# A change to a kernel

A Trainium2 kernel in raw Bass. Each change is traced through the code before it is run; then its result is given, and at the end why.

## The inputs

From the reference program:

~~~python
kernel_name = 'mk_audio_tower_d1_tok_audfeat768_r4_532d23'
~~~

The reference program's inputs, by name, type and shape:

~~~text
x: float32 [64, 1, 16384]
L0_tok_W1: float32 [192, 128]
L0_tok_W2: float32 [192, 192]
L0_tok_b2: float32 [192]
L0_attn_memory: float32 [8, 192]
L0_attn_Wq: float32 [192, 192]
L0_attn_bq: float32 [192]
L0_attn_Wk: float32 [192, 192]
L0_attn_bk: float32 [192]
L0_attn_Wv: float32 [192, 192]
L0_attn_bv: float32 [192]
L0_attn_Wo: float32 [192, 192]
L0_attn_bo: float32 [192]
L0_ffn_w_router: float32 [192, 8]
L0_ffn_wi: float32 [8, 192, 768]
L0_ffn_wo: float32 [8, 768, 192]
~~~

## The kernel

This version passes the check below. Parts that the changes do not touch are left out, as marked.

~~~python
from contextlib import ExitStack
import concourse.bass as bass
from concourse import mybir
F32 = mybir.dt.float32
F32R = mybir.dt.float32r
BF16 = mybir.dt.bfloat16
I32 = mybir.dt.int32
U32 = mybir.dt.uint32
ALU = mybir.AluOpType
ACT = mybir.ActivationFunctionType
AX = mybir.AxisListType
B, L = 64, 16384
PATCH, HOP = 128, 64
NP = (L - PATCH) // HOP + 1
D = 192
DH = D // 2
MEM = 8
NK = NP + MEM
KW = NK + 1
E, F = 8, 768
G = 16
SPG = B // G
S = SPG * NP
C = int(2 * 1.25 * S / E)
TPG = 2 * SPG
J = 3
CP = C // J
CPP = 112
# ... lines 29 to 41 stand in the diff
        ident = both.enter_context(nc.sbuf_tensor("ident", [128, 128], F32))
        with ExitStack() as ctx:
            attention(nc, ctx, x, W1, W2, b2, memory, Wq, bq, Wk, bk, Wv, bv, Wo, bo, Wr,
                      routes, ident, h2_dram, xs_dram, ys_dram)
        with ExitStack() as ctx:
            experts(nc, ctx, wi, wo, routes, ident, h2_dram, xs_dram, ys_dram, out)
def wait(eng, sem, value):
    if isinstance(value, int) and value <= 0:
        return
    eng.wait_ge(sem, value)
def settle(eng, passed):
    eng.sem_inc(passed, 1)
def attention(nc, ctx, x, W1, W2, b2, memory, Wq, bq, Wk, bk, Wv, bv, Wo, bo, Wr,
              routes, ident, h2_dram, xs_dram, ys_dram):
    def sb(name, shape, dt=F32):
        return ctx.enter_context(nc.sbuf_tensor(name, shape, dt))
    def psum(name, shape):
        return ctx.enter_context(nc.psum_tensor(name, shape, F32))
    def sem(name):
        return ctx.enter_context(nc.semaphore(name))
# ... lines 62 to 67 left out
    bias_sb = sb("bias_sb", [DH, 3, 2])
    bo_sb = sb("bo_sb", [128, D])
# ... lines 70 to 81 stand in the diff
    h = sb("h", [128, 4, 2, D])
    c = sb("c", [128, 2, D])
    cT = [sb(f"cT_{p}", [128, 2, 2, KW], F32R) for p in ("hi", "lo")]
# ... lines 85 to 98 stand in the diff
    rtotal = sb("rtotal", [128, 2])
    ps_h = psum("ps_h", [128, 512])
# ... lines 101 to 104 left out
    ps_p = psum("ps_p", [128, 4, 256])
    ps_x = ps_h[:, 0:256]
    ps_lg = ps_c[:, 0, 0:2 * E]
    ps_o = ps_p[:].rearrange("p k n -> p (k n)")[:, 0:2 * D].rearrange("p (k d) -> p k d", k=2)
    loads = sem("setup_loads")
    zeroed = sem("slots_zeroed")
# ... lines 111 to 114 left out
    split_hi = sem("folded_split_hi")
    split_lo = sem("folded_split_lo")
# ... lines 117 to 119 left out
    patch_tr = sem("patch_transposed")
    patch_hi = sem("patchT_hi_ready")
    patch_lo = sem("patchT_lo_ready")
    h_mm = sem("tokens_made")
# ... lines 124 to 131 stand in the diff
    cT_lo = sem("cT_lo_ready")
    q_mm = sem("q_made")
    q_hi = sem("q_hi_ready")
    q_lo = sem("q_lo_ready")
    v_mm = sem("v_made")
    v_hi = sem("v_hi_ready")
    v_lo = sem("v_lo_ready")
    s_mm = sem("scores_made")
# ... lines 140 to 145 stand in the diff
    pv_mm = sem("attended_made")
    rt_ready = sem("rtotal_ready")
    h2_ready = sem("h2_ready")
# ... lines 149 to 156 stand in the diff
    lg_mm = sem("logits_made")
    lg_kept = sem("logits_kept")
    dve_passed = sem("vector_waits_passed")
    sp_passed = sem("sync_waits_passed")
    pool_passed = sem("gpsimd_waits_passed")
# ... lines 162 to 178 left out
    def _(sp):
# ... lines 180 to 185 left out
        with nc.allow_non_contiguous_dma(reason="small vectors, once"):
            for i, b in enumerate((bq, bk, bv)):
                sp.dma_start(bias_sb[:, i, :], b.rearrange("(t p) -> p t", t=2)).then_inc(loads, 16)
            for t in range(2):
                sp.dma_start(memT[0:DH, t, :], memory[:, t * DH:(t + 1) * DH].rearrange("m p -> p m")).then_inc(loads, 16)
        sp.dma_start(bo_sb[DH:DH + 1, :], bo.rearrange("(a d) -> a d", a=1)).then_inc(loads, 16)
        sp.dma_start(b2_sb[:], b2.rearrange("(a d) -> a d", a=1).to_broadcast([128, D])).then_inc(loads, 16)
        sp.wait_ge(pool_set, 2)
# ... lines 194 to 200 stand in the diff
                if not (isinstance(t, int) and t < 2):
                    sp.wait_ge(patch_tr, t - 1)
                for k in range(2):
                    n = 127 if k and isinstance(t, int) and t == B - 1 else 128
                    src = windows(x, t, k * 128, n)
                    settle(sp, sp_passed)
                    sp.dma_start(patches[0:n, j % 2, k, :], src).then_inc(x_loaded[j % 2], 16)
            if live(3):
                sp.wait_ge(h2_ready, t - 2)
# ... lines 210 to 225 left out
        sp.wait_ge(zeroed, 2 * 16 * (2 * ROWS // 256))
    @block.gpsimd
    def _(pool):
        pool.memset(ident[:], 0.0).then_inc(pool_set, 1)
        pool.memset(zero_sb[:], 0.0).then_inc(pool_set, 1)
        pool.wait_ge(pool_set, 1)
        pool.affine_select(out=ident[:], in_=ident[:], compare_op=ALU.not_equal, fill=1.0, base=0,
                           pattern=[[-1, 128]], channel_multiplier=1).then_inc(pool_set, 1)
        pool.memset(half[:], -0.5).then_inc(pool_set, 1)
        pool.memset(probs[:], 0.0).then_inc(pool_set, 1)
# ... lines 236 to 268 stand in the diff
        act.wait_ge(weights_tr, 2)
        act.activation(w2T[:], ps_h[0:DH, 0:2 * D].rearrange("p (t d) -> p t d", t=2), ACT.Copy).then_inc(weights_cp, 1)
        act.activation(wqkvT[0][:, :, 0:D], ps_v[0:DH, 0:2 * D].rearrange("p (t d) -> p t d", t=2),
                       ACT.Copy).then_inc(weights_cp, 1)
        act.wait_ge(folded, 3)
        act.activation(w21[0][:], ps_q[:, 0, 0:D], ACT.Copy).then_inc(split_hi, 1)
        for k in range(2):
            n = DH + k
            act.activation(qk[0][0:n, k, 0:D + 1], ps_s[0:n, k, 0:D + 1], ACT.Copy).then_inc(split_hi, 1)
        act.wait_ge(split_lo, 4)
# ... lines 279 to 298 stand in the diff
                act.wait_ge(c_tr, n + 1)
                wait(act, s_mm, n - 1)
                act.activation(cT[0][0:DH, r, :, 0:NP], ps_c[0:DH, :, 0:NP], ACT.Copy).then_inc(cT_hi, 1)
            if live(2):
                n = t - 2
                act.wait_ge(npeak_ready, n + 1)
                wait(act, p_tr, n)
                wait(act, rt_ready, n - 1)
                for k in range(2):
                    ins = act.activation(probs[:, k, 0:NK], ps_s[:, k, 0:NK], ACT.Exp, bias=npeak[:, k:k + 1],
                                         scale=SCALE, accum_out=total[:, j % 2, k:k + 1])
                ins.then_inc(exp_done, 1)
            if live(1):
                n = t - 1
                r = (j - 1) % 2
# ... lines 314 to 321 stand in the diff
                n = t - 4
# ... lines 323 to 328 stand in the diff
        dve.wait_ge(weights_tr, 4)
        for i in range(1, 3):
            src = ps_q if i == 1 else ps_c
# ... lines 332 to 337 left out
        for k in range(2):
# ... lines 339 to 348 stand in the diff
        dve.wait_ge(split_lo, 2)
        for r in range(2):
            dve.tensor_tensor(cT[1][0:DH, r, :, NP:NK], memT[0:DH, :, :],
                              cT[0][0:DH, r, :, NP:NK].bitcast(F32), ALU.subtract)
        dve.wait_ge(folded, 4)
        dve.tensor_copy(vo_sb[0:DH, 0, :], ps_h[0:DH, 0:D])
        dve.tensor_copy(vo_sb[0:DH + 1, 1, :], ps_v[0:DH + 1, 0:D]).then_inc(split_lo, 1)
        dve.wait_ge(split_lo, 3)
        dve.tensor_tensor(vo_sb[DH:DH + 1, 1, :], vo_sb[DH:DH + 1, 1, :], bo_sb[DH:DH + 1, :],
                          ALU.add).then_inc(split_lo, 1)
        dve.wait_ge(split_hi, 3)
        dve.tensor_tensor(w21[1][:], ps_q[:, 0, 0:D], w21[0][:].bitcast(F32), ALU.subtract)
        for k in range(2):
            n = DH + k
            dve.tensor_tensor(qk[1][0:n, k, 0:D + 1], ps_s[0:n, k, 0:D + 1],
                              qk[0][0:n, k, 0:D + 1].bitcast(F32), ALU.subtract)
        dve.wait_ge(split_hi, 5)
        for k in range(2):
# ... lines 367 to 374 stand in the diff
                ins = dve.bn_stats(stats[:, which, k, :], src[:, k, :])
            ins.then_inc(st_ready, 1)
            dve.wait_ge(st_ready, n + 1)
            settle(dve, dve_passed)
            for k in range(2):
                ins = dve.bn_aggr(mv[:, which, k, :], stats[:, which, k, :])
            ins.then_inc(mv_ready, 1)
        def low(dst, src, hi, hi_ready, lo_ready, n):
            dve.wait_ge(hi_ready, n + 1)
# ... lines 384 to 393 stand in the diff
            if live(2):
                n = t - 2
                dve.wait_ge(s_mm, n + 1)
                dve.tensor_reduce(peak[:], ps_s[:, :, 0:NK], AX.X, ALU.max).then_inc(peak_ready, 1)
# ... lines 398 to 403 stand in the diff
                dve.wait_ge(exp_done, n + 1)
                dve.reciprocal(rtotal[:], total[:, r, :]).then_inc(rt_ready, 1)
                dve.wait_ge(rt_ready, n + 1)
# ... lines 407 to 439 stand in the diff
                kept = routes[:, bass.ds(n * 20, 20)].rearrange("p (k r) -> p k r", k=2)
                dve.tensor_copy(kept[:, :, 0:E], ps_lg.rearrange("p (k e) -> p k e", k=2)).then_inc(lg_kept, 1)
        all_iterations(dve, body)
    @block.tensor
    def _(pe):
        pe.wait_ge(loads, 16 * (NLOADS - 1))
        pe.wait_ge(pool_set, 6)
        for w, bank in ((w2_sb, ps_h), (wqkv_sb[0], ps_v), (wqkv_sb[1], ps_q), (wqkv_sb[2], ps_c)):
            for k in range(2):
                for i in range(2):
                    dst = bank[0:DH, k * D + i * DH:k * D + (i + 1) * DH] if bank in (ps_h, ps_v) \
# ... lines 451 to 463 left out
        for i in range(2):
            n = DH + i
            for k in range(2):
                ins = pe.matmul((ps_v if i else ps_h)[0:n, 0:D], wqkvT[2][:, k, i * DH:i * DH + n], wo_sb[:, k, :],
                                start=(k == 0), stop=(k == 1))
        ins.then_inc(folded, 1)
# ... lines 470 to 499 stand in the diff
                wait(pe, h_ready, n)
# ... lines 501 to 506 stand in the diff
                wait(pe, lg_kept, n - 3)
# ... lines 508 to 510 left out
                ins.then_inc(c_tr, 1)
            if live(2):
# ... lines 513 to 515 left out
                wait(pe, exp_done, n)
                for k in range(2):
                    ins = product(ps_s[:, k, 0:KW],
# ... lines 519 to 536 stand in the diff
                for k in range(2):
                    ins = product(ps_h[:, k * D:(k + 1) * D],
# ... lines 539 to 544 stand in the diff
                pe.wait_ge(cT_lo, n + 1)
                wait(pe, q_lo, n)
# ... lines 547 to 552 left out
            if live(4):
                n = t - 4
                pe.wait_ge(c2_ready, n + 1)
# ... lines 556 to 583 left out
def experts(nc, ctx, wi, wo, routes, ident, h2_dram, xs_dram, ys_dram, out):
    def sb(name, shape, dt=F32):
        return ctx.enter_context(nc.sbuf_tensor(name, shape, dt))
    def psum(name, shape):
        return ctx.enter_context(nc.psum_tensor(name, shape, F32))
    def sem(name):
# ... lines 590 to 603 stand in the diff
    toksum = sb("toksum", [128, TPG])
    top = sb("top", [128, TPG, 8])
    topi = sb("topi", [128, TPG, 8], U32)
# ... lines 607 to 620 left out
    before = sb("before", [128, 128], BF16)
    ones = sb("ones", [128, 128], BF16)
    which = sb("which", [128, TPG, E])
# ... lines 624 to 626 left out
    raw_main = area[:, 0:F]
    raw_rest = area[:, F:2 * F]
# ... lines 629 to 631 left out
    ps_x = psum("ps_xT", [128, 2, 512])
    ps_h = psum("ps_hid", [128, 3, 512])
    ps_y = psum("ps_y", [128, 2, 512])
    ps_r = psum("ps_route", [128, 2, 256])
    consts = sem("consts_set")
# ... lines 637 to 642 stand in the diff
    x_lo = sem("xT_lo_ready")
    h_mm = sem("hidden_made")
# ... lines 645 to 652 left out
    exp_done = sem("route_exp_done")
    mask_ready = sem("mask_ready")
# ... lines 655 to 660 stand in the diff
    back_in = sem("back_in")
# ... lines 662 to 667 left out
    pool_passed = sem("gpsimd_passed")
# ... lines 669 to 678 left out
    def _(sp):
        def load_x(g, e):
# ... lines 681 to 684 left out
            first = (g % 2) * ROWS + e * SLOTS
            settle(sp, sp_passed)
            sp.dma_start(xrow[:, e % 2, :, :].rearrange("p j d -> p (j d)"),
                         xs_dram[bass.ds(first, SLOTS), :].rearrange("(p j) d -> p (j d)", j=J)) \
                .then_inc(x_in[e % 2], 16)
# ... lines 690 to 706 stand in the diff
        load_x(0, 0)
        load_x(0, 1)
        def body(g, prev, cur, nxt):
            if nxt:
                load_send(g + 1)
            if prev:
                if isinstance(g, int):
                    wait(sp, w_lo, E)
                else:
                    sp.wait_ge(w_lo, E)
                wait(sp, out_done, (g - 1) * (16 * 3 * SPG))
# ... lines 718 to 720 left out
            for e in range(E):
                if cur:
# ... lines 723 to 734 left out
                    first = (g % 2) * ROWS + e * SLOTS
# ... lines 736 to 738 left out
                if prev and e in STORES:
                    for s in STORES[e]:
# ... lines 741 to 745 left out
                        for lo, hi in ((0, 112), (112, 127)):
                            sp.dma_start(out[bass.ds(b, 1), 128 + lo:128 + hi, :].rearrange("b p d -> p (b d)"),
                                         back[lo:hi, 2 * s + 1, :]).then_inc(out_done, 16)
        all_groups(sp, body)
        sp.wait_ge(out_done, G * 16 * 3 * SPG)
    @block.gpsimd
    def _(pool):
        n = [0]
        def mark(ins):
            n[0] += 1
            ins.then_inc(consts, 1)
        mark(pool.memset(before[:], 1.0))
# ... lines 758 to 767 stand in the diff
        mark(pool.memset(ring[:], float(ROWS)))
        for s in scan:
            mark(pool.memset(s[:, 0:9, :], 0.0))
        pool.wait_ge(consts, n[0])
        mark(pool.affine_select(out=before[:], in_=before[:], compare_op=ALU.is_gt, fill=0.0, base=0,
                                pattern=[[1, 128]], channel_multiplier=-1))
        oddfar = far[:].rearrange("p k (s o) -> p k s o", o=2)[:, :, :, 1]
        mark(pool.affine_select(out=oddfar, in_=oddfar, compare_op=ALU.is_gt, fill=2 * FAR, base=127,
                                pattern=[[0, 2], [0, SPG]], channel_multiplier=-1))
        mark(pool.tensor_copy(which[:].rearrange("p t e -> p (t e)"), whichi[:]))
        pool.wait_ge(consts, n[0])
        oddwhich = which[:].rearrange("p (s o) e -> p s o e", o=2)[:, :, 1, :]
        mark(pool.affine_select(out=oddwhich, in_=oddwhich, compare_op=ALU.is_gt, fill=100.0, base=127,
                                pattern=[[0, SPG], [0, E]], channel_multiplier=-1))
        assert n[0] == NCONSTS
# ... lines 783 to 796 stand in the diff
            settle(pool, pool_passed)
            for t in range(TPG):
# ... lines 799 to 803 left out
        def fetch(g, t):
# ... lines 805 to 809 left out
            if t >= 4 or not (isinstance(g, int) and g == 0):
                pool.wait_ge(comb, g * TPG + (t - 3))
# ... lines 812 to 834 left out
        all_groups(pool, body)
# ... lines 836 to 851 stand in the diff
        high_weights(0)
        exponentials(0)
        act.wait_ge(consts, NCONSTS)
        high_x(0, 0)
        def body(g, prev, cur, nxt):
            for e in range(E):
                if cur:
                    wait(act, y_mm, g * (2 * E) + 2 * e)
                    for f in range(FT):
                        act.wait_ge(h_mm, g * (FT * E) + (FT * e + f + 1))
                        act.activation(hid[0][:, f, :], ps_h[:, f % 3, 0:C], ACT.Relu).then_inc(h_hi, 1)
# ... lines 863 to 871 left out
                    act.activation(yrow[0:CP, e % 2, 2, :], ps_y[0:CP, 1, 0:D], ACT.Copy).then_inc(y_act, 1)
                if nxt and e == 0:
                    exponentials(g + 1)
# ... lines 875 to 886 stand in the diff
            ins.then_inc(route, 1)
# ... lines 888 to 891 left out
        def route_logits(g):
            step(g, 1, dve.tensor_copy(rt[:].rearrange("p t r -> p (t r)"), routes[:, bass.ds(g * 80, 80)]))
            step(g, 2, dve.tensor_reduce(tokmax[:], rt[:, :, 0:E], AX.X, ALU.max))
            step(g, 3, dve.tensor_tensor(expo[:], rt[:, :, 0:E], spread(tokmax[:], E), ALU.subtract), True)
        def normed(g, tiles):
# ... lines 897 to 904 stand in the diff
            step(g, 4, dve.tensor_reduce(toksum[:], expo[:], AX.X, ALU.add))
            step(g, 5, dve.reciprocal(toksum[:], toksum[:]), True)
            for t in range(TPG):
# ... lines 908 to 918 left out
        def route_slots(g):
# ... lines 920 to 922 left out
            for i, d in enumerate((1, 2, 4, 8)):
                src, dst = scan[i % 2], scan[1 - i % 2]
# ... lines 925 to 940 left out
            dve.tensor_tensor(ret_new[:, 1, :].bitcast(F32), gate[:].rearrange("p k t -> p (k t)"), ok[:],
                              ALU.mult).then_inc(route, 1)
            dve.scalar_tensor_tensor(send_idx[:], slot[:], ring[:, 0:1], miss[:], ALU.add, ALU.add) \
                .then_inc(idx_ready, 1)
        def add_expert(g, t):
# ... lines 946 to 949 left out
            for k, done in ((0, comb_half), (1, comb)):
                i = k * TPG + t
                dve.scalar_tensor_tensor(back[:, t, :], got[:, t % 4, k, :], ret_use[:, 1, i:i + 1].bitcast(F32),
                                         back[:, t, :], ALU.mult, ALU.add).then_inc(done, 1)
                dve.wait_ge(done, g * TPG + (t + 1))
        dve.wait_ge(consts, NCONSTS)
        route_logits(0)
# ... lines 957 to 962 stand in the diff
                dve.tensor_copy(ret_use[:], ret_mid[:]).then_inc(use_ready, 1)
# ... lines 964 to 968 left out
            for e in range(E):
                if cur:
                    for f in range(FT):
# ... lines 972 to 977 stand in the diff
                        low_x(g + 1, 0)
                    dve.wait_ge(y_mm, g * (2 * E) + (2 * e + 1))
                    if not (isinstance(g, int) and g == 0 and e < 2):
                        dve.wait_ge(y_out[e % 2], g * (16 * E // 2) + 16 * (e // 2))
                    dve.tensor_copy(yrow[0:CP, e % 2, 0:2, :].rearrange("p j d -> p (j d)"),
                                    ps_y[0:CP, 0, 0:2 * D]).then_inc(y_dve, 1)
                if nxt:
# ... lines 985 to 987 left out
                    if e == 1:
                        route_choice(g + 1)
                        normed(g + 1, range(4, 8)).then_inc(send_ready, 1)
# ... lines 991 to 997 left out
    def _(pe):
        pe.wait_ge(consts, NCONSTS)
        PASSES = ((0, 0), (0, 1), (1, 0))
        def transpose_x(g, e):
# ... lines 1002 to 1011 stand in the diff
            m = mask[:].rearrange("p k t e -> p (k t e)")
# ... lines 1013 to 1016 left out
        def body(g, prev, cur, nxt):
            if not cur:
                return
            for e in range(E):
                first = isinstance(g, int) and g == 0
# ... lines 1022 to 1036 stand in the diff
                elif nxt:
                    transpose_x(g + 1, 0)
                if not (first and e == 0):
# ... lines 1040 to 1048 left out
                    if j:
                        ins.then_inc(y_mm, 1)
# ... lines 1051 to 1057 stand in the diff
        'L0_attn_bk', 'L0_attn_Wv', 'L0_attn_bv', 'L0_attn_Wo', 'L0_attn_bo', 'L0_ffn_w_router', 'L0_ffn_wi',
        'L0_ffn_wo']
# ... lines 1060 to 1073 left out
~~~

## The check

Each version is built for the chip and then run in the instruction-level simulator with its race detector on. The run must end, and the outputs must be finite and agree with the reference within bounds. A version can fail by a data race, a semaphore race, a deadlock, NaN or inf, wrong values, a read of memory that it has not written, or a refusal by the build. The simulator fills memory that was never written with NaN and refuses most reads of bytes that still belong to an earlier tile. The race detector takes semaphore waits and drains, with what follows from them, as order. Queue order serves between TensorE's matmuls and transposes, except in the row-tile case below; on another engine it does not order a compute instruction's write after an earlier compute instruction's read, whatever the distance. It also counts as data races, when nothing orders them, two engines on one PSUM bank and 32-partition quadrant, reads included; two matmuls from different row tiles of one tiling mode into one bank and quadrant; and two Pool instructions in which different Q7 cores both read or both write the same 16 partitions, the cores being counted from each operand's start partition. A wait on an engine's compute instruction covers its earlier compute instructions. Most reads of SBUF or PSUM bytes last written under another tensor's name are refused, padding included.

## Change 1, to the kernel above

~~~diff
--- before.py
+++ after.py
@@ -29,13 +29,14 @@
 SLOTS = CPP * J
 ROWS = E * SLOTS
 FT = F // 128
+DW = 256
 SCALE = float(D) ** -0.5
 EPS = 1e-5
 FAR = float(1 << 20)
 LAGS = 4
 def audio_tower(nc, x, W1, W2, b2, memory, Wq, bq, Wk, bk, Wv, bv, Wo, bo, Wr, wi, wo, out):
     h2_dram = nc.dram_tensor("h2_scratch", (B, 2, 128, D), F32, kind="Internal").ap()
-    xs_dram = nc.dram_tensor("slots_in", (2 * ROWS, D), F32, kind="Internal").ap()
+    xs_dram = nc.dram_tensor("slots_in", (2 * ROWS, DW), F32, kind="Internal").ap()
     ys_dram = nc.dram_tensor("slots_out", (2 * ROWS, D), F32, kind="Internal").ap()
     with ExitStack() as both:
         routes = both.enter_context(nc.sbuf_tensor("routes", [128, B * 20], F32))
@@ -70,12 +71,13 @@
     b2_sb = sb("b2_sb", [128, D])
     wr_sb = sb("wr_sb", [DH, 2, E])
     memT = sb("memT", [128, 2, MEM])
-    zero_sb = sb("zero_sb", [128, 2 * D])
+    zero_sb = sb("zero_sb", [128, 2 * DW])
     vo_sb = sb("vo_sb", [128, 2, D])
     w21 = [sb(f"w21_{p}", [128, D], F32R) for p in ("hi", "lo")]
     qk = [sb(f"qk_{p}", [128, 2, D + 1], F32R) for p in ("hi", "lo")]
     vo = [sb(f"vo_{p}", [128, 2, D], F32R) for p in ("hi", "lo")]
-    vmem = [sb(f"vmem_{p}", [128, D], F32R) for p in ("hi", "lo")]
+    vmem = sb("vmem", [128, D], F32R)
+    mem3 = sb("mem3", [128, 2, 128])
     half = sb("half", [128, 2])
     patches = sb("patches", [128, 2, 2, PATCH])
     patchT = [sb(f"patchT_{p}", [128, 256], F32R) for p in ("hi", "lo")]
@@ -85,14 +87,15 @@
     qT = [sb(f"qT_{p}", [128, 2, 2, 256], F32R) for p in ("hi", "lo")]
     v = [sb(f"v_{p}", [128, 2, 2, D], F32R) for p in ("hi", "lo")]
     probs = sb("probs", [128, 2, 384])
-    probsT = [sb(f"probsT_{p}", [128, 3, 256], F32R) for p in ("hi", "lo")]
+    probsT = [sb(f"probsT_{p}", [128, n, 256], F32R) for p, n in (("hi", 3), ("lo", 2))]
     h2 = sb("h2", [128, 2, 2, D])
     c2 = sb("c2", [128, 2, D])
     c2T = sb("c2T", [DH, 2, 256])
     stats = sb("stats", [128, 2, 2, 6])
     mv = sb("mv", [128, 2, 2, 2])
     vare = sb("vare", [128, 2, 2])
-    rstd = sb("rstd", [128, 2, 2])
+    nmean = sb("nmean", [128, 2, 2])
+    scales = sb("scales", [128, 2, 2, 2])
     peak = sb("peak", [128, 2])
     npeak = sb("npeak", [128, 2])
     total = sb("total", [128, 2, 2])
@@ -124,8 +127,7 @@
     h_ready = sem("tokens_ready")
     st1 = sem("stats1_ready")
     mv1 = sem("mean_var1_ready")
-    ve1 = sem("var_eps1_ready")
-    rs1 = sem("rstd1_ready")
+    sc1 = sem("scales1_steps")
     c_ready = sem("c_ready")
     c_tr = sem("c_transposed")
     cT_hi = sem("cT_hi_ready")
@@ -140,6 +142,7 @@
     peak_ready = sem("peak_ready")
     npeak_ready = sem("npeak_ready")
     exp_done = sem("exp_done")
+    mem_twice = sem("memory_probs_copied")
     p_tr = sem("probs_transposed")
     pT_hi = sem("probsT_hi_ready")
     pT_lo = sem("probsT_lo_ready")
@@ -149,8 +152,8 @@
     h2_stored = [sem(f"h2_stored_{i}") for i in range(2)]
     st2 = sem("stats2_ready")
     mv2 = sem("mean_var2_ready")
-    ve2 = sem("var_eps2_ready")
-    rs2 = sem("rstd2_ready")
+    sc2 = sem("scales2_steps")
+    sc_kept = sem("scales_kept")
     c2_ready = sem("c2_ready")
     c2_tr = sem("c2_transposed")
     c2T_ready = sem("c2T_ready")
@@ -194,7 +197,7 @@
         for slots in (xs_dram, ys_dram):
             flat = slots.rearrange("(n p r) d -> n p (r d)", p=128, r=2)
             for n in range(2 * ROWS // 256):
-                sp.dma_start(flat[n], zero_sb[:]).then_inc(zeroed, 16)
+                sp.dma_start(flat[n], zero_sb[:, 0:flat.shape[2]]).then_inc(zeroed, 16)
         def body(g, j, live):
             t = g * 4 + j
             if live(0):
@@ -236,33 +239,35 @@
         pool.wait_ge(pool_set, 5)
         pool.memset(memT[DH:DH + 1, :, :], 1.0).then_inc(pool_set, 1)
         pool.wait_ge(pool_set, 6)
-        def norm(n, which, mv_ready, ve_ready, rs_ready):
+        def norm(n, which, mv_ready, done, applied):
             pool.wait_ge(mv_ready, n + 1)
+            wait(pool, applied, n)
             settle(pool, pool_passed)
-            pool.tensor_scalar(vare[:, which, :], mv[:, which, :, 1], EPS, None, ALU.add).then_inc(ve_ready, 1)
-            pool.wait_ge(ve_ready, n + 1)
-            pool.tensor_tensor(rstd[:, which, :], vare[:, which, :], half[:], ALU.pow).then_inc(rs_ready, 1)
-            pool.wait_ge(rs_ready, n + 1)
+            pool.tensor_scalar(vare[:, which, :], mv[:, which, :, 1], EPS, None, ALU.add)
+            pool.tensor_scalar(nmean[:, which, :], mv[:, which, :, 0], -1.0, None, ALU.mult).then_inc(done, 1)
+            pool.wait_ge(done, n * 3 + 1)
+            pool.tensor_tensor(scales[:, which, :, 0], vare[:, which, :], half[:], ALU.pow).then_inc(done, 1)
+            pool.wait_ge(done, n * 3 + 2)
+            pool.tensor_tensor(scales[:, which, :, 1], nmean[:, which, :], scales[:, which, :, 0],
+                               ALU.mult).then_inc(done, 1)
         def body(g, j, live):
             t = g * 4 + j
+            if live(2):
+                pool.wait_ge(exp_done, t - 1)
+                settle(pool, pool_passed)
+                for k in range(2):
+                    copies = probs[:, k, 288:352].rearrange("p (i m) -> p i m", i=2)[:, :, 0:MEM - 1]
+                    ins = pool.tensor_copy(copies, probs[:, k, 256:NK].unsqueeze(1).to_broadcast([128, 2, MEM - 1]))
+                ins.then_inc(mem_twice, 1)
+            if live(0):
+                norm(t, 0, mv1, sc1, c_ready)
             if live(3):
                 n = t - 3
-                norm(n, 1, mv2, ve2, rs2)
-                wait(pool, c2_tr, n)
+                norm(n, 1, mv2, sc2, c2_ready)
+                pool.wait_ge(sc2, n * 3 + 3)
                 settle(pool, pool_passed)
-                for k in range(2):
-                    ins = pool.tensor_scalar(c2[:, k, :], h2[:, (j + 1) % 2, k, :], mv[:, 1, k, 0:1],
-                                             rstd[:, 1, k:k + 1], ALU.subtract, ALU.mult)
-                ins.then_inc(c2_ready, 1)
-            if live(0):
-                n = t
-                norm(n, 0, mv1, ve1, rs1)
-                wait(pool, c_tr, n)
-                settle(pool, pool_passed)
-                for k in range(2):
-                    ins = pool.tensor_scalar(c[:, k, :], h[:, j, k, :], mv[:, 0, k, 0:1],
-                                             rstd[:, 0, k:k + 1], ALU.subtract, ALU.mult)
-                ins.then_inc(c_ready, 1)
+                kept = routes[:, bass.ds(n * 20, 20)].rearrange("p (k r) -> p k r", k=2)
+                pool.tensor_copy(kept[:, :, E:E + 2], scales[:, 1, :, :]).then_inc(sc_kept, 1)
         all_iterations(pool, body)
     @block.scalar
     def _(act):
@@ -279,20 +284,25 @@
         act.activation(vo[0][0:DH, 0, :], vo_sb[0:DH, 0, :], ACT.Copy).then_inc(split_hi, 1)
         act.activation(vo[0][0:DH + 1, 1, :], vo_sb[0:DH + 1, 1, :], ACT.Copy).then_inc(split_hi, 1)
         act.wait_ge(vmem_mm, 1)
-        act.activation(vmem[0][0:MEM - 1, :], ps_h[0:MEM - 1, 0:D], ACT.Copy).then_inc(split_hi, 1)
+        act.activation(vmem[:], ps_h[:, 0:D], ACT.Copy).then_inc(split_hi, 1)
         act.wait_ge(mem_set, 1)
+        def normed(dst, src, which):
+            for k in range(2):
+                ins = act.activation(dst[:, k, :], src[:, k, :], ACT.Identity, bias=scales[:, which, k, 1:2],
+                                     scale=scales[:, which, k, 0:1])
+            return ins
         def body(g, j, live):
             t = g * 4 + j
+            if live(0):
+                n = t
+                act.wait_ge(patch_tr, n + 1)
+                wait(act, h_mm, n)
+                act.activation(patchT[0][:], ps_x, ACT.Copy).then_inc(patch_hi, 1)
             if live(3):
                 n = t - 3
                 act.wait_ge(p_tr, n + 1)
                 wait(act, pv_mm, n)
                 act.activation(probsT[0][:], ps_p[:, 0:3, :], ACT.Copy).then_inc(pT_hi, 1)
-            if live(0):
-                n = t
-                act.wait_ge(patch_tr, n + 1)
-                wait(act, h_mm, n)
-                act.activation(patchT[0][:], ps_x, ACT.Copy).then_inc(patch_hi, 1)
             if live(1):
                 n = t - 1
                 r = (j - 1) % 2
@@ -314,8 +324,14 @@
                 act.wait_ge(q_mm, n + 1)
                 wait(act, s_mm, n - 1)
                 act.activation(qT[0][0:DH + 1, r, :, :], ps_q[0:DH + 1, :, :], ACT.Copy).then_inc(q_hi, 1)
-                act.wait_ge(v_mm, n + 1)
-                wait(act, pv_mm, n - 1)
+            if live(0):
+                n = t
+                act.wait_ge(sc1, n * 3 + 3)
+                wait(act, c_tr, n)
+                normed(c, h[:, j], 0).then_inc(c_ready, 1)
+            if live(1):
+                act.wait_ge(v_mm, t)
+                wait(act, pv_mm, t - 2)
                 act.activation(v[0][:, r, :, :], ps_v[:, 0:2 * D].rearrange("p (t d) -> p t d", t=2),
                                ACT.Copy).then_inc(v_hi, 1)
             if live(4):
@@ -323,6 +339,11 @@
                 act.wait_ge(c2_tr, n + 1)
                 wait(act, lg_mm, n)
                 act.activation(c2T[:], ps_c[0:DH, :, :], ACT.Copy).then_inc(c2T_ready, 1)
+            if live(3):
+                n = t - 3
+                act.wait_ge(sc2, n * 3 + 3)
+                wait(act, c2_tr, n)
+                normed(c2, h2[:, (j + 1) % 2], 1).then_inc(c2_ready, 1)
         all_iterations(act, body)
     @block.vector
     def _(dve):
@@ -339,10 +360,11 @@
             for r in range(2):
                 dve.memset(cT[k][0:DH, r, :, NP:KW].bitcast(F32), 0.0)
                 dve.memset(cT[k][DH:DH + 1, r, :, :].bitcast(F32), 1.0 - k)
-            ins = dve.memset(vmem[k][:].bitcast(F32), 0.0)
-        ins.then_inc(split_lo, 1)
+        dve.memset(mem3[:], 0.0).then_inc(split_lo, 1)
         dve.wait_ge(split_lo, 1)
         dve.wait_ge(pool_set, 6)
+        for i in range(3):
+            dve.tensor_copy(mem3[0:DH + 1, :, 32 * i:32 * i + MEM - 1], memT[0:DH + 1, :, 1:MEM])
         for r in range(2):
             ins = dve.tensor_copy(cT[0][0:DH, r, :, NP:NK], memT[0:DH, :, :])
         ins.then_inc(split_lo, 1)
@@ -367,8 +389,7 @@
             n = DH + k
             ins = dve.tensor_tensor(vo[1][0:n, k, :], vo_sb[0:n, k, :], vo[0][0:n, k, :].bitcast(F32), ALU.subtract)
         dve.wait_ge(split_hi, 6)
-        ins = dve.tensor_tensor(vmem[1][0:MEM - 1, :], ps_h[0:MEM - 1, 0:D],
-                                vmem[0][0:MEM - 1, :].bitcast(F32), ALU.subtract)
+        ins = dve.tensor_tensor(vmem[64:96, :], ps_h[64:96, 0:D], vmem[64:96, :].bitcast(F32), ALU.subtract)
         ins.then_inc(mem_set, 1)
         def mean_variance(n, src, which, st_ready, mv_ready):
             for k in range(2):
@@ -384,10 +405,13 @@
             dve.tensor_tensor(dst, src, hi.bitcast(F32), ALU.subtract).then_inc(lo_ready, 1)
         def body(g, j, live):
             t = g * 4 + j
-            if live(3):
-                low(probsT[1][:], ps_p[:, 0:3, :], probsT[0][:], pT_hi, pT_lo, t - 3)
             if live(0):
                 low(patchT[1][:], ps_x, patchT[0][:], patch_hi, patch_lo, t)
+            if live(3):
+                dve.wait_ge(pT_hi, t - 2)
+                low3 = probsT[0][32:64, 2, :]
+                dve.tensor_tensor(low3, ps_p[32:64, 2, :], low3.bitcast(F32), ALU.subtract)
+                low(probsT[1][:], ps_p[:, 0:2, :], probsT[0][:, 0:2, :], pT_hi, pT_lo, t - 3)
             if live(1):
                 r = (j - 1) % 2
                 low(cT[1][0:DH, r, :, 0:NP], ps_c[0:DH, :, 0:NP], cT[0][0:DH, r, :, 0:NP], cT_hi, cT_lo, t - 1)
@@ -398,6 +422,15 @@
                 dve.wait_ge(peak_ready, n + 1)
                 wait(dve, exp_done, n)
                 dve.tensor_scalar(npeak[:], peak[:], -SCALE, None, ALU.mult).then_inc(npeak_ready, 1)
+            if live(0):
+                n = t
+                dve.wait_ge(h_mm, n + 1)
+                wait(dve, sc1, n * 3)
+                dve.tensor_tensor(h[:, j, :, :], ps_h[:, 0:2 * D].rearrange("p (t d) -> p t d", t=2),
+                                  b2_sb[:].rearrange("p (a d) -> p a d", a=1).to_broadcast([128, 2, D]),
+                                  ALU.add).then_inc(h_ready, 1)
+                dve.wait_ge(h_ready, n + 1)
+                mean_variance(n, h[:, j], 0, st1, mv1)
             if live(3):
                 n = t - 3
                 r = (j - 3) % 2
@@ -407,33 +440,19 @@
                 dve.wait_ge(pv_mm, n + 1)
                 if not (isinstance(t, int) and n < 2):
                     dve.wait_ge(h2_stored[r], (turns(g, j, 3) - 1) * 16)
-                wait(dve, c2_ready, n)
+                    dve.wait_ge(c2_ready, n - 1)
                 for k in range(2):
                     ins = dve.scalar_tensor_tensor(h2[:, r, k, :], ps_o[:, k, :], rtotal[:, k:k + 1],
                                                    h[:, (j - 3) % 4, k, :], ALU.mult, ALU.add)
                 ins.then_inc(h2_ready, 1)
                 dve.wait_ge(h2_ready, n + 1)
+                wait(dve, sc2, n * 3)
                 mean_variance(n, h2[:, r], 1, st2, mv2)
-            if live(0):
-                n = t
-                dve.wait_ge(h_mm, n + 1)
-                wait(dve, c_ready, n)
-                dve.tensor_tensor(h[:, j, :, :], ps_h[:, 0:2 * D].rearrange("p (t d) -> p t d", t=2),
-                                  b2_sb[:].rearrange("p (a d) -> p a d", a=1).to_broadcast([128, 2, D]),
-                                  ALU.add).then_inc(h_ready, 1)
-                dve.wait_ge(h_ready, n + 1)
-                mean_variance(n, h[:, j], 0, st1, mv1)
             if live(1):
                 r = (j - 1) % 2
                 low(qT[1][0:DH + 1, r, :, :], ps_q[0:DH + 1, :, :], qT[0][0:DH + 1, r, :, :], q_hi, q_lo, t - 1)
                 low(v[1][:, r, :, :], ps_v[:, 0:2 * D].rearrange("p (t d) -> p t d", t=2), v[0][:, r, :, :],
                     v_hi, v_lo, t - 1)
-            if live(3):
-                n = t - 3
-                dve.wait_ge(rs2, n + 1)
-                kept = routes[:, bass.ds(n * 20, 20)].rearrange("p (k r) -> p k r", k=2)
-                dve.tensor_copy(kept[:, :, E], mv[:, 1, :, 0])
-                dve.tensor_copy(kept[:, :, E + 1], rstd[:, 1, :])
             if live(4):
                 n = t - 4
                 dve.wait_ge(lg_mm, n + 1)
@@ -470,30 +489,23 @@
         pe.wait_ge(split_lo, 4)
         for k in range(2):
             n = DH + k
-            ins = pe.matmul(ps_h[0:MEM - 1, 0:D], memT[0:n, k, 1:MEM], vo_sb[0:n, k, :], start=(k == 0), stop=(k == 1))
+            ins = pe.matmul(ps_h[:, 0:D], mem3[0:n, k, :], vo_sb[0:n, k, :], start=(k == 0), stop=(k == 1))
         ins.then_inc(vmem_mm, 1)
         pe.wait_ge(mem_set, 1)
         pe.wait_ge(split_hi, 6)
         PASSES = ((0, 0), (0, 1), (1, 0))
-        def product(dst, terms):
+        def product(dst, terms, first=True):
             n = 0
             for stationary, moving in terms:
                 for a, b in PASSES:
-                    ins = pe.matmul(dst, stationary[a], moving[b], start=(n == 0), stop=(n == 3 * len(terms) - 1))
+                    ins = pe.matmul(dst, stationary[a], moving[b], start=(first and n == 0),
+                                    stop=(n == 3 * len(terms) - 1))
                     n += 1
             return ins
         def pair(two, *index):
             return [part[index] for part in two]
         def body(g, j, live):
             t = g * 4 + j
-            if live(3):
-                n = t - 3
-                pe.wait_ge(exp_done, n + 1)
-                wait(pe, h2_ready, n)
-                for i in range(3):
-                    for k in range(2):
-                        ins = pe.transpose(ps_p[:, i, k * 128:(k + 1) * 128], probs[:, k, i * 128:(i + 1) * 128], ident[:])
-                ins.then_inc(p_tr, 1)
             if live(0):
                 n = t
                 pe.wait_ge(x_loaded[j % 2], turns(g, j, 0) * 32)
@@ -501,6 +513,14 @@
                 for k in range(2):
                     ins = pe.transpose(ps_x[:, k * 128:(k + 1) * 128], patches[:, j % 2, k, :], ident[:])
                 ins.then_inc(patch_tr, 1)
+            if live(3):
+                n = t - 3
+                pe.wait_ge(mem_twice, n + 1)
+                wait(pe, h2_ready, n)
+                for i in range(3):
+                    for k in range(2):
+                        ins = pe.transpose(ps_p[:, i, k * 128:(k + 1) * 128], probs[:, k, i * 128:(i + 1) * 128], ident[:])
+                ins.then_inc(p_tr, 1)
             if live(1):
                 n = t - 1
                 pe.wait_ge(c_ready, n + 1)
@@ -519,18 +539,6 @@
                                   [(pair(qT, slice(0, DH + i), r, i, slice(k * 128, (k + 1) * 128)),
                                     pair(cT, slice(0, DH + i), r, i, slice(0, KW))) for i in range(2)])
                 ins.then_inc(s_mm, 1)
-            if live(3):
-                n = t - 3
-                r = (j - 3) % 2
-                pe.wait_ge(pT_lo, n + 1)
-                pe.wait_ge(v_lo, n + 1)
-                for k in range(2):
-                    q = slice(k * 128, (k + 1) * 128)
-                    ins = product(ps_o[:, k, :],
-                                  [(pair(probsT, slice(0, 128), i, q), pair(v, slice(0, 128), r, i, slice(0, D)))
-                                   for i in range(2)]
-                                  + [(pair(probsT, slice(0, 128), 2, q), pair(vmem, slice(0, 128), slice(0, D)))])
-                ins.then_inc(pv_mm, 1)
             if live(0):
                 n = t
                 pe.wait_ge(patch_lo, n + 1)
@@ -539,6 +547,18 @@
                                   [(pair(patchT, slice(0, 128), slice(k * 128, (k + 1) * 128)),
                                     pair(w21, slice(0, 128), slice(0, D)))])
                 ins.then_inc(h_mm, 1)
+            if live(3):
+                n = t - 3
+                r = (j - 3) % 2
+                pe.wait_ge(pT_lo, n + 1)
+                pe.wait_ge(v_lo, n + 1)
+                for k in range(2):
+                    q = slice(k * 128, (k + 1) * 128)
+                    pe.matmul(ps_o[:, k, :], probsT[0][:, 2, q], vmem[:], start=True, stop=False)
+                    ins = product(ps_o[:, k, :],
+                                  [(pair(probsT, slice(0, 128), i, q), pair(v, slice(0, 128), r, i, slice(0, D)))
+                                   for i in range(2)], first=False)
+                ins.then_inc(pv_mm, 1)
             if live(1):
                 n = t - 1
                 r = (j - 1) % 2
@@ -590,14 +610,14 @@
         return ctx.enter_context(nc.semaphore(name))
     PARTS = ("hi", "lo")
     wi_main = [sb(f"wi_main_{p}", [128, E, F], F32R) for p in PARTS]
-    wi_rest = [sb(f"wi_rest_{p}", [128, E // 2, F], F32R) for p in PARTS]
+    wi_rest = sb("wi_rest", [128, E, F], F32R)
     wo_sb = [sb(f"wo_{p}", [128, E, FT, D], F32R) for p in PARTS]
-    xrow = sb("xrow", [CPP, 2, J, D])
+    xrow = sb("xrow", [CPP, 2, J, DW])
     xmain = [sb(f"xmain_{p}", [128, C], F32R) for p in PARTS]
-    xrest = [[sb(f"xrest_{p}_{o}", [128, C], F32R) for p in PARTS] for o in range(2)]
+    xrest = [sb(f"xrest_{p}", [128, C], F32R) for p in PARTS]
     hid = [sb(f"hid_{p}", [128, FT, C], F32R) for p in PARTS]
     yrow = sb("yrow", [CPP, 2, J, D])
-    send = sb("send", [128, TPG, D])
+    send = sb("send", [128, TPG, DW])
     rt = sb("rt", [128, TPG, E + 2])
     expo = sb("expo", [128, TPG, E])
     tokmax = sb("tokmax", [128, TPG])
@@ -637,6 +657,7 @@
     w_in = sem("raw_weights_in")
     w_hi = sem("weights_hi_ready")
     w_lo = sem("weights_lo_ready")
+    w_rest = sem("wi_rest_lo_ready")
     x_in = [sem(f"xrow_in_{i}") for i in range(2)]
     x_tr = sem("x_transposed")
     x_hi = sem("xT_hi_ready")
@@ -655,6 +676,7 @@
     count_mm = sem("counts_made")
     send_ready = sem("send_ready")
     idx_ready = sem("indices_ready")
+    twice = sem("last_features_doubled")
     sent = sem("sent")
     use_ready = sem("return_indices_ready")
     fetched = [sem(f"fetched_{i}") for i in range(4)]
@@ -690,17 +712,16 @@
         def load_weights(e):
             if e:
                 sp.wait_ge(w_lo, e)
-            m = 64 * (e % 2)
-            sp.dma_start(raw_main, wi[e, m:m + 128, :]).then_inc(w_in, 16)
-            if e % 2 == 0:
-                sp.dma_start(raw_rest[64:128, :], wi[e, 128:192, :]).then_inc(w_in, 16)
-                sp.dma_start(raw_rest[0:64, :], wi[e + 1, 0:64, :]).then_inc(w_in, 16)
+                sp.wait_ge(w_rest, e)
+            sp.dma_start(raw_main, wi[e, 0:128, :]).then_inc(w_in, 16)
+            for half in range(2):
+                sp.dma_start(raw_rest[64 * half:64 * half + 64, :], wi[e, 128:192, :]).then_inc(w_in, 16)
             sp.dma_start(raw_wo, wo[e].rearrange("(f p) d -> p f d", p=128)).then_inc(w_in, 16)
         def load_send(g):
             if not (isinstance(g, int) and g == 0):
                 sp.wait_ge(sent, g * 256)
             settle(sp, sp_passed)
-            sp.dma_start(send[:], h2_dram[bass.ds(g * SPG, SPG)].rearrange("s k p d -> p (s k) d")) \
+            sp.dma_start(send[:, :, 0:D], h2_dram[bass.ds(g * SPG, SPG)].rearrange("s k p d -> p (s k) d")) \
                 .then_inc(send_in, 16)
         load_weights(0)
         load_send(0)
@@ -758,10 +779,6 @@
         mark(pool.memset(ones[:], 1.0))
         mark(pool.memset(far[:], FAR))
         mark(pool.iota(whichi[:], pattern=[[0, TPG], [1, E]], base=0, channel_multiplier=0))
-        for o in range(2):
-            for part in xrest[o]:
-                pool.wait_ge(consts, n[0])
-                mark(pool.memset(part[64 * o:64 * o + 64, :].bitcast(F32), 0.0))
         pool.wait_ge(consts, n[0])
         mark(pool.memset(yrow[:], 0.0))
         pool.wait_ge(consts, n[0])
@@ -783,14 +800,14 @@
         def low_weights(e):
             pool.wait_ge(w_hi, e + 1)
             pool.tensor_tensor(wi_main[1][:, e, :], raw_main, wi_main[0][:, e, :].bitcast(F32), ALU.subtract)
-            if e % 2 == 0:
-                pool.tensor_tensor(wi_rest[1][:, e // 2, :], raw_rest, wi_rest[0][:, e // 2, :].bitcast(F32),
-                                   ALU.subtract)
             pool.tensor_tensor(wo_sb[1][:, e, :, :], raw_wo, wo_sb[0][:, e, :, :].bitcast(F32),
                                ALU.subtract).then_inc(w_lo, 1)
         def dispatch(g):
+            pool.wait_ge(send_ready, g + 1)
+            settle(pool, pool_passed)
+            pool.tensor_copy(send[:, :, D:DW], send[:, :, 128:D]).then_inc(twice, 1)
+            pool.wait_ge(twice, g + 1)
             pool.wait_ge(idx_ready, g + 1)
-            pool.wait_ge(send_ready, g + 1)
             if not (isinstance(g, int) and g < 2):
                 for i in range(2):
                     pool.wait_ge(x_in[i], (g - 1) * (16 * E // 2))
@@ -836,16 +853,14 @@
     @block.scalar
     def _(act):
         def high_weights(e):
-            act.wait_ge(w_in, 16 * (2 * (e + 1) + 2 * (e // 2 + 1)))
+            act.wait_ge(w_in, 64 * (e + 1))
             act.activation(wi_main[0][:, e, :], raw_main, ACT.Copy)
-            if e % 2 == 0:
-                act.activation(wi_rest[0][:, e // 2, :], raw_rest, ACT.Copy)
+            act.activation(wi_rest[:, e, :], raw_rest, ACT.Copy)
             act.activation(wo_sb[0][:, e, :, :], raw_wo, ACT.Copy).then_inc(w_hi, 1)
         def high_x(g, e):
             act.wait_ge(x_tr, g * E + (e + 1))
-            main, rest, p = (0, 1, 64) if e % 2 == 0 else (1, 0, 0)
-            act.activation(xmain[0][:], ps_x[:, main, 0:C], ACT.Copy)
-            act.activation(xrest[e % 2][0][p:p + 64, :], ps_x[p:p + 64, rest, 0:C], ACT.Copy).then_inc(x_hi, 1)
+            act.activation(xmain[0][:], ps_x[:, 0, 0:C], ACT.Copy)
+            act.activation(xrest[0][:], ps_x[:, 1, 0:C], ACT.Copy).then_inc(x_hi, 1)
         def exponentials(g):
             act.wait_ge(route, g * STEPS + 3)
             act.activation(expo[:], expo[:], ACT.Exp).then_inc(exp_done, 1)
@@ -875,12 +890,14 @@
         all_groups(act, body)
     @block.vector
     def _(dve):
+        def low_weights(e):
+            dve.wait_ge(w_hi, e + 1)
+            lower = wi_rest[64:128, e, :]
+            dve.tensor_tensor(lower, raw_rest[64:128, :], lower.bitcast(F32), ALU.subtract).then_inc(w_rest, 1)
         def low_x(g, e):
             dve.wait_ge(x_hi, g * E + (e + 1))
-            main, rest, p = (0, 1, 64) if e % 2 == 0 else (1, 0, 0)
-            dve.tensor_tensor(xmain[1][:], ps_x[:, main, 0:C], xmain[0][:].bitcast(F32), ALU.subtract)
-            dve.tensor_tensor(xrest[e % 2][1][p:p + 64, :], ps_x[p:p + 64, rest, 0:C],
-                              xrest[e % 2][0][p:p + 64, :].bitcast(F32), ALU.subtract).then_inc(x_lo, 1)
+            dve.tensor_tensor(xmain[1][:], ps_x[:, 0, 0:C], xmain[0][:].bitcast(F32), ALU.subtract)
+            dve.tensor_tensor(xrest[1][:], ps_x[:, 1, 0:C], xrest[0][:].bitcast(F32), ALU.subtract).then_inc(x_lo, 1)
         def spread(ap, n):
             return ap.unsqueeze(len(ap.shape)).to_broadcast(list(ap.shape) + [n])
         def step(g, i, ins, go_on=False):
@@ -897,8 +914,8 @@
             dve.wait_ge(route, g * STEPS + 1)
             dve.wait_ge(send_in, (g + 1) * 16)
             for t in tiles:
-                ins = dve.tensor_scalar(send[:, t, :], send[:, t, :], rt[:, t, E:E + 1], rt[:, t, E + 1:E + 2],
-                                        ALU.subtract, ALU.mult)
+                ins = dve.tensor_scalar(send[:, t, 0:D], send[:, t, 0:D], rt[:, t, E:E + 1], rt[:, t, E + 1:E + 2],
+                                        ALU.mult, ALU.add)
             return ins
         def route_choice(g):
             dve.wait_ge(exp_done, g + 1)
@@ -957,6 +974,7 @@
         normed(0, range(TPG)).then_inc(send_ready, 1)
         route_choice(0)
         route_slots(0)
+        low_weights(0)
         low_x(0, 0)
         def body(g, prev, cur, nxt):
             if prev:
@@ -972,6 +990,8 @@
                         dve.wait_ge(h_hi, g * (FT * E) + (FT * e + f + 1))
                         dve.scalar_tensor_tensor(hid[1][:, f, :], ps_h[:, f % 3, 0:C], 0.0,
                                                  hid[0][:, f, :].bitcast(F32), ALU.max, ALU.subtract).then_inc(h_lo, 1)
+                    if isinstance(g, int) and g == 0 and e + 1 < E:
+                        low_weights(e + 1)
                     if e + 1 < E:
                         low_x(g, e + 1)
                     elif nxt:
@@ -1002,10 +1022,10 @@
             pe.wait_ge(x_in[e % 2], g * (16 * E // 2) + 16 * (e // 2 + 1))
             if not (isinstance(g, int) and g == 0 and e == 0):
                 pe.wait_ge(x_lo, g * E + e)
-            for part, first in ((0, 0), (1, 64)):
-                for j in range(J):
-                    ins = pe.transpose(ps_x[:, part, j * CP:(j + 1) * CP], xrow[0:CP, e % 2, j, first:first + 128],
-                                       ident[0:CP, 0:CP])
+            for j in range(J):
+                for part in range(2):
+                    ins = pe.transpose(ps_x[:, part, j * CP:(j + 1) * CP],
+                                       xrow[0:CP, e % 2, j, part * 128:(part + 1) * 128], ident[0:CP, 0:CP])
             ins.then_inc(x_tr, 1)
         def count(g):
             pe.wait_ge(mask_ready, g + 1)
@@ -1022,15 +1042,15 @@
                 pe.wait_ge(x_lo, g * E + (e + 1))
                 if first:
                     pe.wait_ge(w_lo, e + 1)
+                    pe.wait_ge(w_rest, e + 1)
                 for f in range(FT):
                     if not (first and e == 0 and f < 3):
                         pe.wait_ge(h_lo, g * (FT * E) + (FT * e + f - 2))
-                    n = 0
-                    for w, xx in (([p[:, e, f * 128:(f + 1) * 128] for p in wi_main], xmain),
-                                  ([p[:, e // 2, f * 128:(f + 1) * 128] for p in wi_rest], xrest[e % 2])):
-                        for a, b in PASSES:
-                            ins = pe.matmul(ps_h[:, f % 3, 0:C], w[a], xx[b][:], start=(n == 0), stop=(n == 5))
-                            n += 1
+                    cols = slice(f * 128, (f + 1) * 128)
+                    rest = wi_rest[:, e, cols]
+                    terms = [(wi_main[a][:, e, cols], xmain[b]) for a, b in PASSES] + [(rest, part) for part in xrest]
+                    for n, (w, xx) in enumerate(terms):
+                        ins = pe.matmul(ps_h[:, f % 3, 0:C], w, xx[:], start=(n == 0), stop=(n == len(terms) - 1))
                     ins.then_inc(h_mm, 1)
                 if e + 1 < E:
                     transpose_x(g, e + 1)
@@ -1051,7 +1071,7 @@
                 if nxt and e == 1:
                     count(g + 1)
         all_groups(pe, body)
-NCONSTS = 16
+NCONSTS = 12
 ADDS = ((), (0,), (1,), (2,), (3,), (4,), (5,), (6, 7))
 STORES = {3: (0,), 5: (1,), 7: (2, 3)}
 _INS = ['x', 'L0_tok_W1', 'L0_tok_W2', 'L0_tok_b2', 'L0_attn_memory', 'L0_attn_Wq', 'L0_attn_bq', 'L0_attn_Wk',
~~~

### Trace

1. Hunks in order.
- DW = 256; `xs_dram`, `zero_sb`, `xrow`, `send` widen; zero DMA sliced.
- `vmem` becomes one tile; new `mem3`; `probsT` lo has 2 blocks; `rstd` gives way to `nmean`, `scales`.
- Semaphores sc1, sc2, sc_kept, mem_twice, w_rest, twice added.
- Pool: `norm` writes `scales`; copies inside `probs`; `scales` kept to `routes`.
- ACT: full `vmem` copy; c and c2 normed here; blocks reordered.
- DVE: `mem3` set; in-place lo on `vmem[64:96]` and `probsT[0][32:64, 2]`; blocks reordered, waits on c_ready and c2_ready replaced.
- PE: vmem matmul over 128 columns; single memory matmul; blocks reordered.
- Experts: `wi_rest` [128, E, F], `xrest` pair, new loads, doubling of `send`, DVE `low_weights`, 5 matmuls, NCONSTS 12.

2. Expert SBUF, per partition. wi_main 2×8×768×4 = 49152; wo 2×8×6×192×4 = 73728; wi_rest 24576, as before (2×4×768×4). C = int(2.5×1020/8) = 318: xrest falls from 4 to 2 tiles, −2544. xrow +2×3×64×4 = 1536; send +8×64×4 = 2048. Net +1040 bytes. Several allocations are left out, so the total cannot be formed.

3. Zero DMA. ROWS = 2688; `flat[n]` is [128, 512] for xs and [128, 384] for ys; `zero_sb` has 512 columns, all memset. 21 DMAs each, count unchanged.

4. Values of the stacked memory product. NP = 255, NK = 263. `probs[256:263]` is 7 wide, matching MEM−1. Copies land at 288..294 and 320..326, so block 2 rows 32..38 and 64..70. `mem3` columns 0, 32, 64 hold memT[1:8], so `vmem` rows 0..6, 32..38, 64..70 hold v. After the subtractions: rows 0.. hi·hi, rows 32.. lo·hi, rows 64.. hi·lo; the three PASSES. Other rows are zero from `memset(mem3)` and `memset(probs)`. `ps_o[:, 0]` is columns 0..191 and `ps_o[:, 1]` 192..383 of one bank; group 0 ends before group 1's start=True, which clears bits only, as the Trainium skill's "PSUM — Partial Sum Buffer" states.

5. `mem3` setup. Memset incs split_lo 1, DVE waits it, then copies; PE waits `split_lo, 4`, covering them. The cT memsets precede the `mem3` memset and are covered by the same wait.

6. Pool copy in `probs`. At t it waits exp_done ≥ t−1 (exp of n = t−2). Exp n waited `p_tr, n`, so transposes of n−1, the earlier readers of 288.., are done. PE waits `mem_twice, n + 1`. The next exp waits p_tr n+1, which follows mem_twice n+1. All partitions start at 0, so each Q7 core keeps its own.

7. `mv[:, 0]`. DVE waits `sc1, n * 3` before the h add; that is Pool's last step of n−1, covering its reads. `scales[:, 0]`: Pool waits c_ready ≥ n before rewriting; `vare` and `nmean` rewrites follow mv1 n+1, which follows sc1 3n. c: ACT waits `c_tr, n`.

8. h ring without `wait(dve, c_ready, n)`. At t=4, h[:, 0] is rewritten. ACT's read of it at n=0: sc1 ≥ 12 is Pool's norm(3), which waited c_ready ≥ 3. DVE's own read at t=3 (h2, n=0) was followed by `wait_ge(h2_ready, 1)`. Both closed.

9. h2 ring. `c2_ready, n - 1` covers normed of n−2, same r, and `(j + 1) % 2` equals `(j - 3) % 2`. `sc2, n * 3` guards `mv[:, 1]`.

10. `scales[:, 1]` has a second reader: `pool.tensor_copy(kept..., scales[:, 1, :, :]).then_inc(sc_kept, 1)` at trip n. Is the rewrite at n+1, `pool.tensor_tensor(scales[:, which, :, 0], ...)`, ordered after it? Its waits: mv2 n+2, c2_ready n+1, sc2 3n+4, plus those earlier in the trip. No printed line waits on sc_kept. With n=0: copy at t=3. Pool at t=4 runs the probs copy (mem_twice 3), then norm(4, 0) with `wait_ge(done, n * 3 + 1)` on sc1 = 13. That increment comes from the nmean `tensor_scalar`, a Pool compute instruction issued after the kept copy; a wait on an engine's compute instruction covers its earlier compute instructions. Likewise `wait_ge(sc2, 4)` inside norm(1, 1) precedes the scales write. So this closes.

11. `routes` across phases: the kept copy moved from DVE to Pool, and DVE reads `routes` in `route_logits`. For the last n=63 nothing printed waits sc_kept. The block boundary between the phases is left out; the final copy is followed on Pool by no attention instruction. In experts DVE waits `consts, NCONSTS`, incremented by later Pool instructions, which covers it.

12. `probsT[0][32:64, 2]`. DVE reads `ps_p[32:64, 2]` after pT_hi; the following `low` incs pT_lo and covers it; PE waits pT_lo. ACT's next overwrite waits pv_mm n. Both SBUF operands start at 32; a 32-partition start at 32 is quadrant aligned.

13. ps_h under the new PE order. ps_x transposes at t wait `h_ready, n`. h matmul waits patch_lo. ps_p transposes wait h2_ready n, which follows pv_mm. ps_s: DVE reduce then exp as before. ps_c: c transposes wait c_ready and lg_kept; the c2 transpose waits other than c2_ready and the v matmul waits are left out.

14. Deadlock, trip t. PE: patch_tr, p_tr (mem_twice from Pool t−1), c_tr (c_ready t, from ACT t−1), scores, h_mm, pv, q, then c2_ready t−3 from ACT t−1, c2_tr, v. ACT t waits sc1 3t+3, needing Pool t, mv1, DVE h add, h_mm t; DVE reaches it after npeak, needing only exp_done of the previous trip. Pool t first waits exp t−1, issued by ACT t before normed. ACT's last block needs sc2, from mv2, from pv_mm; c2_tr n comes from PE t. DVE's q_hi waits follow both. No cycle appears.

15. Weights. Four DMAs per expert give 64(e+1). The next load waits w_lo and w_rest. Order at g=0: DVE low_weights(e+1) after hid lo of e; PE needs w_rest e+1, already issued. ACT's high_weights(e+1) placement and SP's load are left out; the load needs w_rest e+1−... that is w_rest ≥ e+1 for load e+1, given by low_weights(e), issued a step earlier. Sum: rows 0..63 w hi, 64..127 w lo, against doubled x hi and lo: four products, correct.

16. `send`. Pool writes columns 192..255 after send_ready and, by queue, after the previous scatter DMAs read `send`. send_ready g+1 follows send_in, whose load waited `sent, g * 256`. The printed e==1 line norms tiles 4..7 and incs, covering earlier DVE tiles. The scatter waits twice. Rows of xs are 256 wide, zeroed. `rt` holds rstd and −mean·rstd; mult then add matches.

17. NCONSTS: four marked memsets removed, 16 − 4 = 12. The removed waits recur in the next line. `high_x` and `low_x` share ps_x banks, ordered by x_hi; xmain rewrite follows x_tr, which follows the matmuls in PE order.

18. No certain fault was found. The riskiest new access is the rewrite of `scales[:, 1]` over Pool's kept copy, closed by `pool.wait_ge(done, n * 3 + 1)`. Remaining doubt lies in the reordered PSUM sharing with left-out waits and in expert SBUF space. The version is expected to pass.

Verdict before the run: it passes the check (chance of passing: 62 in 100).

### Result

The version passed the check.

## Why change 1 passed

A near version failed with a data race:

~~~text
RaceCondition: Serialization hazard (Pool instruction with Q7 core 4 reading SBUF partitions 64-79 then Pool instruction with Q7 core 0 reading SBUF partitions 64-79): the earlier instruction completes at semaphore $181 >= 512 and engine Pool has only waited for $181 >= 256 when the current instruction issues; two Q7 cores both reading, or both writing, the same 16 SBUF partitions at the same time can corrupt data and hang the Pool engine (seen on trn2 hardware). Make the Pool engine wait for the earlier instruction's completion before it issues the current one.
Earlier instruction:
[cut]
~~~

From that version to this one (the hunks that bear on the fault; one other is left out):

~~~diff
--- before.py
+++ after.py
@@ -713,4 +713,5 @@
             if e:
                 sp.wait_ge(w_lo, e)
+                sp.wait_ge(w_rest, e)
             sp.dma_start(raw_main, wi[e, 0:128, :]).then_inc(w_in, 16)
             for half in range(2):
@@ -799,10 +800,5 @@
         def low_weights(e):
             pool.wait_ge(w_hi, e + 1)
-            pool.tensor_tensor(wi_main[1][:, e, :], raw_main, wi_main[0][:, e, :].bitcast(F32),
-                               ALU.subtract).then_inc(w_full, 1)
-            lower = wi_rest[64:128, e, :]
-            pool.wait_ge(w_full, 2 * e + 1)
-            pool.tensor_tensor(lower, raw_rest[64:128, :], lower.bitcast(F32), ALU.subtract).then_inc(w_full, 1)
-            pool.wait_ge(w_full, 2 * e + 2)
+            pool.tensor_tensor(wi_main[1][:, e, :], raw_main, wi_main[0][:, e, :].bitcast(F32), ALU.subtract)
             pool.tensor_tensor(wo_sb[1][:, e, :, :], raw_wo, wo_sb[0][:, e, :, :].bitcast(F32),
                                ALU.subtract).then_inc(w_lo, 1)
@@ -895,4 +891,8 @@
     @block.vector
     def _(dve):
+        def low_weights(e):
+            dve.wait_ge(w_hi, e + 1)
+            lower = wi_rest[64:128, e, :]
+            dve.tensor_tensor(lower, raw_rest[64:128, :], lower.bitcast(F32), ALU.subtract).then_inc(w_rest, 1)
         def low_x(g, e):
             dve.wait_ge(x_hi, g * E + (e + 1))
@@ -975,4 +975,5 @@
         route_choice(0)
         route_slots(0)
+        low_weights(0)
         low_x(0, 0)
         def body(g, prev, cur, nxt):
@@ -990,4 +991,6 @@
                         dve.scalar_tensor_tensor(hid[1][:, f, :], ps_h[:, f % 3, 0:C], 0.0,
                                                  hid[0][:, f, :].bitcast(F32), ALU.max, ALU.subtract).then_inc(h_lo, 1)
+                    if isinstance(g, int) and g == 0 and e + 1 < E:
+                        low_weights(e + 1)
                     if e + 1 < E:
                         low_x(g, e + 1)
@@ -1040,4 +1043,5 @@
                 if first:
                     pe.wait_ge(w_lo, e + 1)
+                    pe.wait_ge(w_rest, e + 1)
                 for f in range(FT):
                     if not (first and e == 0 and f < 3):
~~~

The risky place is the low half of the new `wi_rest`, `lower = wi_rest[64:128, e, :]`, whose operands start at partition 64. In the near version Pool ran this subtract. The check counts Q7 cores from each operand's start partition, so core 0 read partitions 64-79, which core 4 reads in an instruction starting at 0. The deciding rule is the message's: two Q7 cores reading the same 16 partitions need a completion wait between them, a hazard seen on trn2.

The earlier instruction is cut from the message. It completes at 512 with 256 waited, which matches `sp.wait_ge(sent, g * 256)`, so it is likely a scatter DMA of `dispatch(1)`. The `w_full` waits around the subtract covered Pool's own subtracts, not that completion. The kernel before the change subtracted the whole `raw_rest` from partition 0, where the cores coincide.

This version issues it as `dve.tensor_tensor(lower, raw_rest[64:128, :], lower.bitcast(F32), ALU.subtract).then_inc(w_rest, 1)`. The Pool compute instructions that the change adds start at partition 0. `dve.wait_ge(w_hi, e + 1)` orders it after ACT's copy, `sp.wait_ge(w_rest, e)` holds back the next load into `raw_rest`, and `pe.wait_ge(w_rest, e + 1)` holds back the matmuls. Both SBUF inputs start at 64, in one quadrant.

The trace in hindsight. Step 15 held the deciding waits but never asked why the subtract at partition 64 stays off Pool; step 18 ranked `scales[:, 1]` riskiest instead. Step 14, "needing only exp_done of the previous trip", is false: DVE also waits `s_mm, n + 1` from PE's same trip, plus patch_hi, pT_hi and cT_hi; PE issues the scores before the h matmul, so no cycle follows. Step 16, "by queue", is false: the order comes from `sent, g * 256` through send_in and send_ready. Steps 11, 13, 15 and 16 rested partly on left-out lines. The pass settles expert SBUF space (+1040 bytes) and, for the simulator, the reordered PSUM sharing.

To carry over. When a change adds a compute instruction on a partition slice that does not start at 0, check its engine. On Pool it needs a wait for completion or an explicit drain after every earlier Pool instruction, not yet known complete, in which a different Q7 core reads the same 16 partitions that it reads, or writes the same 16 that it writes, likely including DMAs issued from that queue.
